# A change to a kernel

A Trainium2 kernel in raw Bass. Each change is traced through the code before it is run; then its result is given, and at the end why.

## The inputs

From the reference program:

~~~python
kernel_name = 'mk_hybrid_d2_jaxref_r8_174a96'
~~~

The reference program's inputs, by name, type and shape:

~~~text
L0_attn_a_x: float32 [2, 1024, 128]
L0_attn_a_Wq: float32 [1024, 128]
L0_attn_a_Wk: float32 [256, 128]
L0_attn_a_Wv: float32 [256, 128]
L0_attn_a_Wo: float32 [128, 1024]
L0_attn_a_qA: float32 [8, 128]
L0_attn_a_qB: float32 [1024, 8]
L0_attn_a_kA: float32 [8, 128]
L0_attn_a_kB: float32 [256, 8]
L0_attn_a_vA: float32 [8, 128]
L0_attn_a_vB: float32 [256, 8]
L0_attn_a_oA: float32 [8, 1024]
L0_attn_a_oB: float32 [128, 8]
L0_attn_b_Wq: float32 [128, 128]
L0_attn_b_bq: float32 [128]
L0_attn_b_Wk: float32 [128, 128]
L0_attn_b_bk: float32 [128]
L0_attn_b_Wv: float32 [128, 128]
L0_attn_b_bv: float32 [128]
L0_attn_b_Wo: float32 [128, 128]
L0_attn_b_bo: float32 [128]
L0_ffn_gate_query: float32 [16, 128]
L0_ffn_log_temp: float32 []
L0_ffn_w1: float32 [16, 128, 512]
L0_ffn_b1: float32 [16, 512]
L0_ffn_w2: float32 [16, 512, 128]
L0_ffn_b2: float32 [16, 128]
L1_attn_a_Wq: float32 [128, 128]
L1_attn_a_Wk: float32 [128, 128]
L1_attn_a_Wv: float32 [128, 128]
L1_attn_a_Wo: float32 [128, 128]
L1_attn_b_time_decay: float32 [128]
L1_attn_b_time_first: float32 [128]
L1_attn_b_time_mix_k: float32 [1, 1, 128]
L1_attn_b_time_mix_v: float32 [1, 1, 128]
L1_attn_b_time_mix_r: float32 [1, 1, 128]
L1_attn_b_W_key: float32 [128, 128]
L1_attn_b_W_value: float32 [128, 128]
L1_attn_b_W_receptance: float32 [128, 128]
L1_attn_b_W_output: float32 [128, 128]
L1_ffn_ln1_w: float32 [128]
L1_ffn_c_attn_w: float32 [128, 384]
L1_ffn_c_proj_w: float32 [128, 128]
L1_ffn_ln2_w: float32 [128]
L1_ffn_router_w: float32 [128, 8]
L1_ffn_w1: float32 [128, 2048]
L1_ffn_w2: float32 [2048, 128]
~~~

## The kernel

This version passes the check below. Parts that the changes do not touch are left out, as marked.

~~~python
from contextlib import ExitStack, contextmanager
import concourse.bass as bass
from concourse import mybir
import numpy as np
F32 = mybir.dt.float32
U32 = mybir.dt.uint32
BF16 = mybir.dt.bfloat16
F32R = mybir.dt.float32r
ALU = mybir.AluOpType
ACT = mybir.ActivationFunctionType
AX = mybir.AxisListType.X
P = 128
B, T = 2, 1024
NT = T // P
TT = B * NT
N = B * T
HALF = 512
MASKED = -1.0e30
NQ, NKV, HD, RANK = 16, 4, 64, 8
REP = NQ // NKV
LORA_SCALE = 16 / RANK
NH, HD8 = 16, 8
L0B_SCALE = 1.0 / np.sqrt(HD8 * 2.0) / 1.5
E0, DFF0, CAP, SINK = 16, 512, 32, 6
POOL_SLOTS = 3
LN_SERIES = 0.01
E1, F1, TOPK = 8, 256, 2
# ... lines 28 to 34 stand in the diff
        if self.names[name] > 1:
            name = f"{name}_{self.names[name]}"
        return self.ctx.enter_context(self.nc.sbuf_tensor(name, shape, dt))
@contextmanager
def phase(S, n_sems):
    sems = S.pool[:n_sems]
    with S.nc.Block() as block:
        yield block, sems
    nums = [s.num for s in sems]
    S.nc.multi_engine_barrier(list(S.nc.engines), sems_to_clear=range(min(nums), max(nums) + 1))
class Chain:
    def __init__(self, eng, sem):
        self.eng, self.sem, self.n = eng, sem, 0
# ... lines 48 to 51 left out
    def wait(self):
        self.eng.wait_ge(self.sem, self.n)
    def link(self, ins):
        self.mark(ins)
        self.wait()
def load(S, pairs):
    with phase(S, 1) as (block, (landed,)):
        @block.sync
        def _(sp):
            for dst, src in pairs:
                sp.dma_start(dst, src).then_inc(landed, 16)
            sp.wait_ge(landed, 16 * len(pairs))
def layer_norm(S, src, wcol=None):
# ... lines 65 to 90 left out
        def _(act):
            act.wait_ge(var_ready, 1)
            act.activation(S.rstd[:], S.rstd[:], ACT.Sqrt).then_inc(std_ready, 1)
            for g in range(TT // 4):
                act.wait_ge(tp_ready, g + 1)
                act.activation(S.XTf[:, g * HALF:(g + 1) * HALF], S.PS[:, g % 2, :], ACT.Copy,
                               scale=1.0 if wcol is None else wcol).then_inc(tp_read, 1)
class Unit:
    def __init__(self, chains, dst, bias=None, add_scale=None, rows=P, func=None, scale=None,
                 row_bias=None):
        self.chains, self.dst, self.bias, self.add_scale, self.rows = chains, dst, bias, add_scale, rows
        self.func, self.scale, self.row_bias = func, scale, row_bias
def products(S, units):
    on_dve = [u.add_scale is not None or u.row_bias is not None or (n % 2 == 0 and u.func is None) for n, u in enumerate(units)]
    before = [sum(on_dve[:n + 1]) for n in range(len(units))]
    def used(u):
        return max(sl.stop for sl, _ in u.chains)
    with phase(S, 3) as (block, (bank_ready, dve_read, act_read)):
# ... lines 109 to 121 left out
        def _(dve):
            for n, u in enumerate(units):
# ... lines 124 to 126 left out
                bank = S.PS[0:u.rows, n % 4, 0:used(u)]
                if u.add_scale is not None:
                    dve.scalar_tensor_tensor(u.dst, bank, u.add_scale, u.dst, ALU.mult, ALU.add).then_inc(dve_read, 1)
                elif u.row_bias is not None:
                    dve.tensor_tensor(u.dst.rearrange("p (t c) -> p t c", c=P), bank.rearrange("p (t c) -> p t c", c=P),
                                      u.row_bias.unsqueeze(1).to_broadcast([P, HALF // P, P]), ALU.add).then_inc(dve_read, 1)
                elif u.scale is not None:
                    dve.tensor_scalar(u.dst, bank, u.scale, None, ALU.mult).then_inc(dve_read, 1)
                elif u.bias is not None:
                    dve.tensor_scalar(u.dst, bank, u.bias, None, ALU.add).then_inc(dve_read, 1)
                else:
                    dve.tensor_copy(u.dst, bank).then_inc(dve_read, 1)
        @block.scalar
        def _(act):
            for n, u in enumerate(units):
# ... lines 142 to 144 left out
                bank = S.PS[0:u.rows, n % 4, 0:used(u)]
                act.activation(u.dst, bank, u.func or (ACT.Identity if u.bias is not None else ACT.Copy),
                               bias=u.bias if u.bias is not None else 0.0,
                               scale=u.scale if u.scale is not None else 1.0).then_inc(act_read, 1)
def channel_units(S, w, dst, src=None, bias=None, func=None, scale=None):
    src = S.XTf if src is None else src
    return [Unit([(slice(0, HALF), [(w, src[:, n * HALF:(n + 1) * HALF])])], dst[:, n * HALF:(n + 1) * HALF],
                 bias=bias, func=func, scale=scale) for n in range(N // HALF)]
def token_units(S, w, dst, src=None, add_scale=None, bias=None):
    src = S.XTf if src is None else src
    units = []
    for g in range(TT // 4):
        chains = [(slice(k * P, (k + 1) * P), [(src[:, (4 * g + k) * P:(4 * g + k + 1) * P], w)]) for k in range(4)]
        units.append(Unit(chains, dst[:, 4 * g:4 * g + 4, :].rearrange("p t c -> p (t c)"), add_scale=add_scale,
                          row_bias=bias))
    return units
def units_of(nk):
    out = []
    for side in range(2):
        js = range(4 * side, 4 * side + 4)
        for kt in range(nk(js[-1])):
            out.append((side, kt, P * next(n for n, j in enumerate(js) if nk(j) > kt)))
    return out
# ... lines 168 to 291 stand in the diff
            def scores(e):
# ... lines 293 to 428 stand in the diff
                        t0 = NT * b + 4 * side
# ... lines 430 to 472 stand in the diff
        def _(pe):
            for g in range(TT // 4):
                for k in range(4):
                    m = pe.transpose(S.PS[:, g, k * P:(k + 1) * P], AO[:, 4 * g + k, :], S.ident[:])
                m.then_inc(turned, 1)
        @block.vector
        def _(dve):
            for g in range(0, TT // 4, 2):
                dve.wait_ge(turned, g + 1)
                dve.tensor_copy(OT[:, g * HALF:(g + 1) * HALF], S.PS[:, g, :]).then_inc(dve_read, 1)
        @block.scalar
        def _(act):
            for g in range(1, TT // 4, 2):
                act.wait_ge(turned, g + 1)
                act.activation(OT[:, g * HALF:(g + 1) * HALF], S.PS[:, g, :], ACT.Copy).then_inc(act_read, 1)
def narrow_attention(S, Q, K, V, nk, tri, use_max):
# ... lines 489 to 504 stand in the diff
def split_b(t):
    return t.rearrange("p (b t) -> p b t", b=B)
RING = 18
def wide_heads(S, Kh, Kl, V, OT):
    PS, total = S.PS, B * REP * NT
    late = 2
    def item(s):
        ps, k = divmod(s, NT)
        return 2 * (ps // 2) + k % 2, 4 * (ps % 2) + k // 2
    with phase(S, 10) as (block, (rows_ready, max_done, exp_done, inv_done, normed, turned, act_copied, dve_copied, pv_done, o_read)):
        def scores(s):
            return PS[:, 2 * (s % 2):2 * (s % 2) + 2, :].rearrange("p a c -> p (a c)")
        @block.tensor
        def _(pe):
            for s in range(total + NT + late + 1):
                if s < total:
                    hh, j = item(s)
                    q, b = S.Qw[:, hh, j * P:(j + 1) * P], hh // REP
                    if s >= 2:
                        pe.wait_ge(exp_done, s - 1)
                    for c0 in (0, HALF):
# ... lines 526 to 529 left out
                if 0 <= t < total:
                    ps, kt = divmod(t, NT)
# ... lines 532 to 541 left out
                if 0 <= v < total:
                    ps, kt = divmod(v, NT)
# ... lines 544 to 592 left out
        def _(pool):
            for s in range(total):
                pool.wait_ge(inv_done, s + 1)
                pool.tensor_scalar(S.Pr[:, s % RING, :], S.Pr[:, s % RING, :], S.rinv4[:, s % 4:s % 4 + 1], None,
                                   ALU.mult).then_inc(normed, 1)
def attention_l0a(S, D):
    with ExitStack() as ctx:
        outer, S.ctx = S.ctx, ctx
        V = S.sb("l0a_v", [P, B, NT, HD])
        Kh, Kl = S.sb("l0a_kh", [P, B, T], F32R), S.sb("l0a_kl", [P, B, T], F32R)
        S.Qw = S.sb("l0a_qw", [P, B * REP, T], F32R)
        S.nmax4, S.rsum4, S.rinv4 = (S.sb(f"l0a_{x}", [P, 4]) for x in ("nmax", "rsum", "rinv"))
# ... lines 605 to 610 left out
        with S.nc.Fori(0, NKV) as g:
# ... lines 612 to 618 left out
            with ExitStack() as S.ctx:
                t_cos, t_sin = S.sb("l0a_tc", [P, 2, HALF]), S.sb("l0a_ts", [P, 2, HALF])
                t_sum, t_hi = S.sb("l0a_sum", [P, 2, HALF]), S.sb("l0a_hi", [P, 2, HALF], F32R)
                jobs = []
                for b in range(B):
                    heads = [(slice(HD * (h % 2), HD * (h % 2 + 1)), S.Qw[0:HD, REP * b + h, :], S.Qw[HD:P, REP * b + h, :])
# ... lines 625 to 646 left out
        S.ctx = outer
def rope_project(S, x, jobs, cosT, sinT, t_cos, t_sin, t_sum, t_hi):
    units = [(job, n) for job in jobs for n in range(T // HALF)]
    with phase(S, 6) as (block, (bank_ready, bank_read, summed, hi_done, lo_done, copied)):
        @block.tensor
        def _(pe):
            for u, ((b, w, ws, scale, targets), n) in enumerate(units):
                if u >= 2:
                    pe.wait_ge(bank_read, 2 * (u - 1))
                xn = x[:, b, n * HALF:(n + 1) * HALF]
                pe.matmul(S.PS[:, 2 * (u % 2), :], w, xn, start=True, stop=True)
                pe.matmul(S.PS[:, 2 * (u % 2) + 1, :], ws, xn, start=True, stop=True).then_inc(bank_ready, 1)
# ... lines 659 to 680 left out
        def _(pool):
            for u, ((b, w, ws, scale, targets), n) in enumerate(units):
                pool.wait_ge(bank_read, 2 * (u + 1))
                if u >= 2:
                    pool.wait_ge(lo_done, u - 1)
                    pool.wait_ge(copied, u - 1)
                pool.tensor_tensor(t_sum[:, u % 2, :], t_cos[:, u % 2, :], t_sin[:, u % 2, :], ALU.add).then_inc(summed, 1)
        @block.scalar
        def _(act):
            for u, ((b, w, ws, scale, targets), n) in enumerate(units):
                act.wait_ge(summed, u + 1)
                act.activation(t_hi[:, u % 2, :], t_sum[:, u % 2, :], ACT.Copy, scale=scale).then_inc(hi_done, 1)
                for ch, hi, lo in targets:
                    ins = act.activation(hi[:, n * HALF:(n + 1) * HALF], t_sum[ch, u % 2, :], ACT.Copy, scale=scale)
                ins.then_inc(copied, 1)
def moe_l0(S, D):
    with ExitStack() as ctx:
        outer, S.ctx = S.ctx, ctx
        tA, dA = S.sb("snk_t", [P, NT, B * E0]), S.sb("snk_d", [P, NT, B * E0])
        R = B * E0
# ... lines 701 to 719 left out
        PS = S.PS
        with phase(S, 9) as (block, (lg, dve_done, to_act, from_act, tp, bc, spread, columns, landed)):
# ... lines 722 to 779 left out
            def _(dve):
# ... lines 781 to 789 left out
                def wide(x):
# ... lines 791 to 890 left out
            def _(pool):
                for s in range(NS - POOL_SLOTS, NS):
                    pool.tensor_scalar(OHT[:, s, :], S.iota[:], idxc[:, s:s + 1], gc[:, s:s + 1],
                                       ALU.is_equal, ALU.mult)
# ... lines 895 to 904 left out
        units = []
# ... lines 906 to 913 left out
        S.ctx = outer
def attention_l0b(S, D):
    with ExitStack() as ctx:
        outer, S.ctx = S.ctx, ctx
        Q, K, V = (S.sb(f"l0b_{x}", [P, N]) for x in "qkv")
        w, bias = S.w["L0_attn_b"], S.b_rows
        with ExitStack() as S.ctx:
# ... lines 921 to 924 left out
            chunks = [(QKt[:, i, NT * b:NT * (b + 1), :], (Q, K)[i][:, b * T:(b + 1) * T]) for i in range(2) for b in range(B)]
            with phase(S, 9) as (block, (squared, summed, rooted, inverse, done, divided, turned, copied, halved)):
# ... lines 927 to 938 left out
                def _(dve):
                    ch = Chain(dve, done)
                    def total(c):
# ... lines 942 to 945 left out
                    for c, (x, out) in enumerate(chunks):
# ... lines 947 to 951 left out
                        heads = x.rearrange("p t (h e) -> p t h e", e=HD8)
# ... lines 953 to 965 left out
                def _(pool):
                    pool.tensor_scalar(half_bo[:], bias[:, 3, :], 0.5, None, ALU.mult).then_inc(halved, 1)
                    pool.wait_ge(halved, 1)
                    pool.tensor_tensor(S.X[:], S.X[:], half_bo[:].unsqueeze(1).to_broadcast([P, TT, P]), ALU.add)
        S.ctx = ctx
        OT = narrow_attention(S, Q, K, V, lambda j: j + 1, "diag", False)
        products(S, token_units(S, w["o"], S.X, src=OT, add_scale=0.5))
        S.ctx = outer
def attention_l1a(S, D):
    with ExitStack() as ctx:
        outer, S.ctx = S.ctx, ctx
        Q, K, V = (S.sb(f"l1a_{x}", [P, N]) for x in "qkv")
# ... lines 978 to 982 left out
        S.ctx = outer
def block_l1(S, D):
    with ExitStack() as ctx:
        outer, S.ctx = S.ctx, ctx
# ... lines 987 to 989 left out
            def _(dve):
                dve.tensor_copy(Y[:], S.XN[:]).then_inc(copied, 1)
        layer_norm(S, Y, wcol=S.ln1[:])
# ... lines 993 to 1000 left out
        S.ctx = ctx
        layer_norm(S, Y, wcol=S.ln2[:])
# ... lines 1003 to 1005 left out
            def _(dve):
                dve.tensor_tensor(S.X[:], S.X[:], Y[:], ALU.add).then_inc(added, 1)
        S.ctx = outer
def moe_l1(S, D, Y):
# ... lines 1010 to 1015 left out
    PS = S.PS
# ... lines 1017 to 1021 left out
        def _(sp):
            load_pair(sp, 0, 0, first)
            sp.wait_ge(first, 32)
        psr = PS[:, 0, 0:TT * E1].rearrange("p (t e) -> p t e", e=E1)
        @block.tensor
        def _(pe):
            for t in range(TT):
                m = pe.matmul(psr[:, t, :], S.XTf[:, t * P:(t + 1) * P], S.w["router"], start=True, stop=True)
            m.then_inc(routed, 1)
        @block.scalar
        def _(act):
            act.wait_ge(shifted, 1)
            act.activation(ex[:], lo[:], ACT.Exp).then_inc(exped, 1)
# ... lines 1035 to 1064 left out
            def _(sp):
                load_pair(sp, 1, body * 2 + 1, landed)
                sp.wait_ge(y_ready, 8)
                load_pair(sp, 0, body * 2 + 2, following)
                sp.wait_ge(landed, 32)
                sp.wait_ge(following, 32)
# ... lines 1071 to 1112 left out
def rwkv(S, D):
    with ExitStack() as ctx:
        outer, S.ctx = S.ctx, ctx
# ... lines 1116 to 1118 left out
        K, V, R = (S.sb(f"rw_{x}", [P, N]) for x in "kvr")
# ... lines 1120 to 1135 left out
            def _(act):
                act.activation(wdec[:], S.tdecay[:], ACT.Exp).then_inc(to_act, 1)
# ... lines 1138 to 1140 left out
            def _(act):
                for i in range(3):
                    act.activation(split_b(mixes[i]), Xs[:, :, 1:T1], ACT.Copy, scale=S.tmix[:, i:i + 1]).then_inc(scaled, 1)
            @block.vector
            def _(dve):
                for i in range(3):
                    dve.wait_ge(scaled, i + 1)
                    out = split_b(mixes[i])
                    dve.scalar_tensor_tensor(out, Xs[:, :, 0:T], om[:, i:i + 1], out, ALU.mult, ALU.add)
        products(S, [unit for name, dst, src in (("k", K, mix), ("v", V, A), ("r", R, Bc))
                     for unit in channel_units(S, S.w["rwkv"][name], dst, src=src, func=ACT.Sigmoid if name == "r" else None)])
# ... lines 1152 to 1205 left out
        S.ctx = outer
SQUARES = ["l0b_q", "l0b_k", "l0b_v", "l0b_o", "l1a_q", "l1a_k", "l1a_v", "l1a_o", "c_proj",
           "rw_k", "rw_v", "rw_r", "rw_o"]
PACKED = [(n, P) for n in SQUARES + ["ident", "hidden", "hidden_t", "group", "ones"]] + [
    ("c_attn", 3 * P), ("router", E1), ("gq", E0), ("ln1", 1), ("ln2", 1), ("tmix", 3),
    ("tdecay", 1), ("tfirst", 1), ("iota", T), ("tokid", NT)]
def program(nc, D, out, layers=range(8)):
    with ExitStack() as ctx:
        S = Stage(nc, ctx)
        S.X, S.XN = S.sb("x_res", [P, TT, P]), S.sb("x_norm", [P, TT, P])
        S.XTf = S.sb("x_norm_t", [P, N])
        S.stats, S.mv, S.rstd = S.sb("ln_stats", [P, TT, 6]), S.sb("ln_mv", [P, TT, 2]), S.sb("ln_rstd", [P, TT])
        S.PS = ctx.enter_context(nc.psum_tensor("psum_banks", [P, 8, HALF], F32))
        packed, c0, at = S.sb("packed", [P, sum(w for _, w in PACKED)]), 0, {}
        for name, w in PACKED:
            at[name], c0 = packed[:, c0:c0 + w], c0 + w
        S.ident, S.group, S.ones, S.iota, S.tokid = (at[x] for x in ("ident", "group", "ones", "iota", "tokid"))
        S.ln1, S.ln2, S.tmix, S.tdecay, S.tfirst = (at[x] for x in ("ln1", "ln2", "tmix", "tdecay", "tfirst"))
        S.gq = at["gq"]
        S.ident_b, S.ones_b, S.tri_q = (S.sb(x, [P, P], BF16) for x in ("ident_b", "ones_b", "tri_q"))
        S.tri_k = S.sb("tri_k", [P, HALF], BF16)
        S.w = {"L0_attn_b": {x: at[f"l0b_{x}"] for x in "qkvo"}, "L1_attn_a": {x: at[f"l1a_{x}"] for x in "qkvo"},
               "c_attn": at["c_attn"], "c_proj": at["c_proj"], "router": at["router"],
               "rwkv": {x: at[f"rw_{x}"] for x in "kvro"}}
        S.b_rows = S.sb("b_rows", [P, 4, P])
        S.ltemp = S.sb("ltemp", [P, 1])
        S.q_parts, S.k_parts = (nc.dram_tensor(n, (B, 3, HD8, NH, T), BF16).ap() for n in ("q_parts", "k_parts"))
# ... lines 1233 to 1237 left out
            def _(dve):
                dve.memset(S.ones_b[:], 1.0)
                dve.tensor_copy(S.ident_b[:], S.ident[:])
                dve.tensor_copy(S.tri_q[:], at["hidden"])
                dve.tensor_copy(S.tri_k.rearrange("p (r q) -> p r q", q=P), at["hidden_t"].unsqueeze(1).to_broadcast([P, 4, P]))
# ... lines 1243 to 1248 left out
            def _(sp):
                sp.dma_start(out.rearrange("(t p) c -> p t c", p=P), S.X[:]).then_inc(stored, 16)
                sp.wait_ge(stored, 16)
# ... lines 1252 to 1255 left out
    half = np.concatenate([np.arange(0, HD, 2), np.arange(1, HD, 2)])
    swap = np.concatenate([half[HD // 2:], half[:HD // 2]])
    cols = []
    for g in range(NKV):
        q, k, v = [], [], []
        for pair in range(2):
# ... lines 1262 to 1264 left out
        for order in (half, swap):
# ... lines 1266 to 1316 left out
~~~

## The check

Each version is built for the chip and then run in the instruction-level simulator with its race detector on. The run must end, and the outputs must be finite and agree with the reference within bounds. A version can fail by a data race, a semaphore race, a deadlock, NaN or inf, wrong values, a read of memory that it has not written, or a refusal by the build. The simulator fills memory that was never written with NaN and refuses most reads of bytes that still belong to an earlier tile.

## Change 1, to the kernel above

~~~diff
--- before.py
+++ after.py
@@ -28,7 +28,7 @@
 class Stage:
     def __init__(self, nc, ctx):
         self.nc, self.ctx = nc, ctx
-        self.pool = [ctx.enter_context(nc.semaphore(f"stage_sem{n}")) for n in range(26)]
+        self.pool = [ctx.enter_context(nc.semaphore(f"stage_sem{n}")) for n in range(27)]
         self.names = {}
     def sb(self, name, shape, dt=F32):
         self.names[name] = self.names.get(name, 0) + 1
@@ -168,124 +168,153 @@
 PBUFS, LAG = 4, 2
 def row_jobs(nk):
     if nk(NT - 1) == 1:
-        return [("window", (i,), 0) for i in range(4)]
-    wide = [("wide", (i,), j) for j in (7, 6, 5, 4) for i in range(4)]
-    small = [("two", (a, a + 1), j) for j in (3, 2) for a in (0, 2)] + [("four", (0, 1, 2, 3), j) for j in (1, 0)]
-    out = []
-    for n, job in enumerate(wide):
-        out.append(job)
-        if n % 3 == 1 and small:
-            out.append(small.pop(0))
-    return out + small
+        return [("window", (i,), side) for side in range(2) for i in range(4)], []
+    return ([("quads", (a, a + 1), 0) for a in (0, 2)] + [("pairs", (i,), 1) for i in range(4)]
+            + [(kind, (i,), j) for kind, j in (("three", 2), ("full", 3)) for i in range(4)],
+            [(kind, (i,), j) for kind, j in (("full", 4), ("full", 5), ("three", 6), ("full", 6), ("full", 7), ("tail", 7)) for i in range(4)])
 def side_jobs(ng, nu, nk, use_max, lead):
     steps = [[] for _ in range(ng * nu + LAG + 5)]
+    def spread(events, s0, n):
+        for k, e in enumerate(events):
+            steps[s0 + k * n // len(events)].append(e)
     if use_max:
-        per, last = row_jobs(nk), max(1, nu - 3)
+        first, second = row_jobs(nk)
         for g in range(ng):
-            if g < lead:
-                steps[0] += [("rows", g, job) for job in per] + [("turn", g, 0)]
+            jobs = [("rows", g, job) for job in first + second]
+            whole = ("turn", g, (0, 1))
+            if g >= lead:
+                s0 = 1 + (g - lead) * nu
+                late = 3 if g == lead and second else 0
+                spread(jobs, s0 + late, max(1, nu - 2 - late))
+                steps[s0 + max(1, nu - 3)].append(whole)
+            elif second:
+                steps[0] += jobs[:len(first)] + [("turn", g, (0,))]
+                spread(jobs[len(first):], 1, 3)
+                steps[3].append(("turn", g, (1,)))
             else:
-                s0 = 1 + (g - lead) * nu
-                for n, job in enumerate(per):
-                    steps[s0 + n * last // len(per)].append(("rows", g, job))
-                steps[s0 + last].append(("turn", g, 0))
+                steps[0] += jobs + [whole]
     units = units_of(nk)
     for g in range(ng):
         for side in range(2):
-            steps[1 + g * nu + last_unit(units, side) + LAG + 2].append(("divide", g, side))
-    return steps
-def four_heads(S, AO, nk, tri, use_max, SLOTS):
+            steps[1 + g * nu + last_unit(units, side) + LAG + 1].append(("divide", g, side))
+    return [sorted(events, key=lambda e: e[0] != "rows") for events in steps]
+def last_unit(units, side):
+    return max(u for u, x in enumerate(units) if x[0] == side)
+def four_heads(S, Q, K, V, AO, nk, tri, use_max, SLOTS):
     units, PS, nu, ng = units_of(nk), S.PS, len(units_of(nk)), B * NH // 4
     lead = 0 if not use_max else 2 if nu < 4 else 1
     steps = side_jobs(ng, nu, nk, use_max, lead)
     order = [e for events in steps for e in events]
     number = {e: n for n, e in enumerate(order)}
-    last_rows = {g: max((n for n, e in enumerate(order) if e[0] == "rows" and e[1] == g), default=-1) for g in range(ng)}
-    hpe, base, width = (1, 4, 2 * HALF) if use_max else (2, 2, HALF)
-    K = 75 if use_max else 72
+    turns = [e for e in order if e[0] == "turn"]
+    turn_at = {e: k for k, e in enumerate(turns)}
+    last_rows = {e: max(n for n in range(number[e]) if order[n][:2] == ("rows", e[1])) for e in turns}
+    pairs, ring = (2, (4, 5, 6)) if use_max else (3, (6,))
+    rows_of_stack = 75 if use_max else 72
     keys = P * nk(NT - 1)
     n_load = 4 if keys == T else 6
     total = ng * nu
+    second_batch = {(0, 1, 2)[i] if nu < 4 else (1, 4, 7)[i]: i for i in range(3)}
+    chunks = [(split_b(x)[:, b, :], dst, b) for b in range(B) for x, dst in ((Q, S.q_parts), (K, S.k_parts))]
     def masked_units(U):
         return sum(meets(units[V % nu]) for V in range(U + 1))
     def meets(unit):
         side, kt, _ = unit
         return tri == "window" or 4 * side <= kt < 4 * side + 4
-    with phase(S, 19) as (block, sems):
+    def c_landed(e):
+        return 64 * sum(f[1] % SLOTS == e[1] % SLOTS for f in turns[:turn_at[e] + 1])
+    with phase(S, 27) as (block, sems):
         (cols_ready, exp_done, masked, pv_done, evicted, job_ready, job_read, split_done, c_split, c_copied,
-         summed) = sems[:11]
-        loaded, c_loaded = sems[11:15], sems[15:19]
-        def pair(e, w):
-            m = number[e] % 2
-            return PS.rearrange("p a c -> p (a c)")[:, m * width:m * width + w]
-        def c_psum(g):
-            return pair(("turn", g, 0), 64)[0:96, :].bitcast(BF16)
+         summed, part_done, rest_dve, rest_pool, zeroed, v_ready, ones_set) = sems[:17]
+        stored, loaded, c_loaded = sems[17:19], sems[19:23], sems[23:27]
+        def spare(e, w):
+            return PS[:, ring[number[e] % len(ring)], 0:w]
+        def c_psum(e):
+            return spare(e, 64)[0:48 * len(e[2]), :].bitcast(BF16)
         def slot(g, i):
             return 4 * (g % SLOTS) + i
         @block.sync
         def _(sp):
             def load_group(g):
+                b, h0 = divmod(4 * g, NH)
                 if g >= SLOTS:
-                    sp.wait_ge(cols_ready, (g - SLOTS + 1) * nu * 4 // hpe)
-                b, h0 = divmod(4 * g, NH)
+                    sp.wait_ge(cols_ready, 2 * nu * (g - SLOTS + 1))
+                sp.wait_ge(stored[b], 16 * 6)
                 at = slice(slot(g, 0), slot(g, 0) + 4)
                 if keys == T:
                     sp.dma_start(S.Kst[0:72, at, :],
                                  S.k_parts[b, :, :, h0:h0 + 4, :].rearrange("j d h t -> (j d) h t").unsqueeze(0).to_broadcast([3, 24, 4, T])).then_inc(loaded[g % SLOTS], 16)
                 else:
                     for copy in range(3):
-                        sp.dma_start(S.Kst[24 * copy:24 * (copy + 1), at, 0:keys],
+                        sp.dma_start(S.Kst[24 * copy:24 * (copy + 1), at, :],
                                      S.k_parts[b, :, :, h0:h0 + 4, 0:keys].rearrange("j d h t -> (j d) h t")).then_inc(loaded[g % SLOTS], 16)
                 for part in range(3):
                     sp.dma_start(S.Qst[24 * part:24 * (part + 1), at, :],
                                  S.q_parts[b, part, :, h0:h0 + 4, :].unsqueeze(0).to_broadcast([3, HD8, 4, T])).then_inc(loaded[g % SLOTS], 16)
-            def load_c(g):
-                sp.wait_ge(c_copied, g + 1)
-                for part in range(3):
-                    sp.dma_start(S.Qst[72 + part:73 + part, slot(g, 0):slot(g, 0) + 4, :],
-                                 S.ct[32 * part:32 * (part + 1), g % 2, :]).then_inc(c_loaded[g % SLOTS], 16)
-            for g in range(min(SLOTS, ng)):
+            def load_c(e):
+                k, g, sides = turn_at[e], e[1], e[2]
+                w = 12 * len(sides)
+                sp.wait_ge(c_copied, k + 1)
+                for i in range(4):
+                    sp.dma_start(S.Qst[72:75, slot(g, i), HALF * sides[0]:HALF * (sides[-1] + 1)],
+                                 S.ct[w * i:w * (i + 1), k % 2, :]).then_inc(c_loaded[g % SLOTS], 16)
+            if use_max:
+                for row in range(72, 75):
+                    sp.dma_start(S.Kst[row:row + 1, :, :], S.ones_b[0:4 * SLOTS * keys // P, :]).then_inc(ones_set, 16)
+            def store_batch(b):
+                for i in range(3):
+                    for n in (2 * b, 2 * b + 1):
+                        sp.wait_ge(part_done, 2 * i + n % 2 + 6 * b + 1)
+                        sp.dma_start(chunks[n][1][b, i].rearrange("d h t -> h d t"), S.parts[:, n % 2, i, :]).then_inc(stored[b], 16)
+            store_batch(0)
+            for g in range(SLOTS):
                 load_group(g)
+            for e in turns:
+                if e[1] < lead:
+                    load_c(e)
+            store_batch(1)
             for g in range(ng):
-                if use_max:
-                    if g == 0:
-                        for early in range(lead):
-                            load_c(early)
-                    if g + lead < ng:
-                        load_c(g + lead)
+                for e in turns:
+                    if e[1] == g + lead and g + lead >= lead:
+                        load_c(e)
                 if g + SLOTS < ng:
                     load_group(g + SLOTS)
         @block.tensor
         def _(pe):
             def cols(U, i):
-                (g, u), n = divmod(U, nu), (4 * U + i) // hpe
+                (g, u), n = divmod(U, nu), (4 * U + i) // 2
                 side, kt, c0 = units[u]
                 if i == 0 and u == 0:
                     pe.wait_ge(loaded[g % SLOTS], 16 * n_load * (g // SLOTS + 1))
-                    if use_max:
-                        pe.wait_ge(c_loaded[g % SLOTS], 48 * (g // SLOTS + 1))
-                if i % hpe == 0 and n >= 2:
-                    pe.wait_ge(exp_done, n - 1)
-                m = pe.matmul(PS[:, base + n % 2 * hpe + i % hpe, c0:HALF], S.Kst[0:K, slot(g, i), kt * P:(kt + 1) * P],
-                              S.Qst[0:K, slot(g, i), side * HALF + c0:(side + 1) * HALF], start=True,
+                if i == 0 and use_max and kt == 0:
+                    pe.wait_ge(c_loaded[g % SLOTS], c_landed(next(e for e in turns if e[1] == g and side in e[2])))
+                    if U == 0:
+                        pe.wait_ge(ones_set, 48)
+                if i % 2 == 0 and n >= pairs:
+                    pe.wait_ge(exp_done, n - pairs + 1)
+                bank = 2 * (n % pairs) + i % 2
+                m = pe.matmul(PS[:, bank, c0:HALF], S.Kst[0:rows_of_stack, slot(g, i), kt * P:(kt + 1) * P],
+                              S.Qst[0:rows_of_stack, slot(g, i), side * HALF + c0:(side + 1) * HALF], start=True,
                               stop=not (use_max and meets(units[u])), skip_group_check=True)
                 if use_max and meets(units[u]):
                     c1 = HALF if tri == "window" else c0 + P
-                    m = pe.matmul(PS[:, base + n % 2 * hpe + i % hpe, c0:c1], S.ident_b[:], S.tri_k[:, 0:c1 - c0], start=False,
+                    m = pe.matmul(PS[:, bank, c0:c1], S.ident_b[:], S.tri_k[:, 0:c1 - c0], start=False,
                                   stop=True, skip_group_check=True)
-                if i % hpe == hpe - 1:
+                if i % 2:
                     m.then_inc(cols_ready, 1)
             def values(U):
                 g, u = divmod(U, nu)
                 side, kt, c0 = units[u]
                 b, h0 = divmod(4 * g, NH)
-                pe.wait_ge(exp_done, 4 * (U + 1) // hpe)
+                pe.wait_ge(exp_done, 2 * (U + 1))
+                if u == 0 and h0 == 0:
+                    pe.wait_ge(v_ready, b + 1)
                 if not use_max and meets(units[u]):
                     pe.wait_ge(masked, masked_units(U))
-                if kt == 0 and g >= 1:
-                    pe.wait_ge(evicted, 2 * (g - 1) + side + 1)
+                if kt == 0 and U:
+                    pe.wait_ge(evicted, 2 * g + side)
                 for i in range(4):
-                    m = pe.matmul(PS[32 * i:32 * (i + 1), 6 + side, c0:HALF], S.Vx[:, NT * b + kt, h0 + i, :],
+                    m = pe.matmul(PS[32 * i:32 * (i + 1), 7, c0:HALF], S.Vx[:, NT * b + kt, h0 + i, :],
                                   S.Pt[:, U % PBUFS, i, c0:HALF], start=kt == 0, stop=u == last_unit(units, side),
                                   skip_group_check=True)
                 m.then_inc(pv_done, 1)
@@ -293,136 +322,191 @@
                 _, g, (kind, heads, j) = e
                 if number[e] == 0 or order[number[e] - 1][:2] != ("rows", g):
                     pe.wait_ge(loaded[g % SLOTS], 16 * n_load * (g // SLOTS + 1))
-                where = pair(e, 2 * HALF)
-                def piece(i, jq, at, w, first):
-                    return pe.matmul(where[:, at:at + w], S.Qst[0:72, slot(g, i), jq * P:(jq + 1) * P],
-                                     S.Kst[0:72, slot(g, i), 0:w], start=first, stop=False, skip_group_check=True)
-                def hide(out, n):
-                    return pe.matmul(out, S.ident_b[:], S.tri_q[:].unsqueeze(1).to_broadcast([P, n, P]), start=False, stop=True,
-                                     skip_group_check=True)
-                if kind == "wide":
-                    w = (j + 1) * P
-                    pe.matmul(where[:, 0:HALF], S.Qst[0:72, slot(g, heads[0]), j * P:(j + 1) * P],
-                              S.Kst[0:72, slot(g, heads[0]), 0:HALF], start=True, stop=True, skip_group_check=True)
-                    pe.matmul(where[:, HALF:w], S.Qst[0:72, slot(g, heads[0]), j * P:(j + 1) * P],
-                              S.Kst[0:72, slot(g, heads[0]), HALF:w], start=True, stop=False, skip_group_check=True)
-                    m = hide(where[:, w - P:w].unsqueeze(1), 1)
-                elif kind == "two":
-                    w = (j + 1) * P
+                bank = spare(e, HALF)
+                def piece(i, jq, at, k0, k1, first):
+                    return pe.matmul(bank[:, at:at + k1 - k0], S.Qst[0:72, slot(g, i), jq * P:(jq + 1) * P],
+                                     S.Kst[0:72, slot(g, i), k0:k1], start=first, stop=False, skip_group_check=True)
+                def hide(out):
+                    return pe.matmul(out, S.ident_b[:], S.tri_q[:].unsqueeze(1).to_broadcast([P, out.shape[1], P]), start=False,
+                                     stop=True, skip_group_check=True)
+                i = heads[0]
+                if kind == "full":
+                    m = piece(i, j, 0, 0, HALF, True)
+                    if j == 3:
+                        m = hide(bank[:, 3 * P:].unsqueeze(1))
+                elif kind == "tail":
+                    piece(i, j, 0, HALF, T, True)
+                    m = hide(bank[:, 3 * P:].unsqueeze(1))
+                elif kind == "three":
+                    k0 = (j - 2) * P
+                    piece(i, j, 0, k0, k0 + 3 * P, True)
+                    m = hide(bank[:, 2 * P:3 * P].unsqueeze(1))
+                elif kind == "pairs":
+                    piece(i, 1, 0, 0, 2 * P, True)
+                    piece(i, 5, 2 * P, HALF, HALF + 2 * P, False)
+                    m = hide(bank.rearrange("p (n c) -> p n c", n=2)[:, :, P:])
+                elif kind == "quads":
                     for n, i in enumerate(heads):
-                        piece(i, j, HALF * n, w, True)
-                        m = hide(where[:, HALF * n + w - P:HALF * n + w].unsqueeze(1), 1)
-                elif kind == "four":
-                    w = (j + 1) * P
-                    by = HALF // w
-                    for n0 in range(0, 4, by):
-                        for n in range(n0, n0 + min(by, 4)):
-                            piece(heads[n], j, w * n, w, n == n0)
-                        m = hide(where[:, w * n0:w * n0 + HALF].rearrange("p (n c) -> p n c", c=w)[:, :, w - P:w], by)
+                        piece(i, 0, 2 * P * n, 0, P, n == 0)
+                        piece(i, 4, 2 * P * n + P, HALF, HALF + P, False)
+                    m = hide(bank.rearrange("p (n c) -> p n c", n=4))
                 else:
-                    for side in range(2):
-                        for n in range(4):
-                            piece(heads[0], 4 * side + n, HALF * side + P * n, P, n == 0)
-                        m = hide(where[:, HALF * side:HALF * (side + 1)].rearrange("p (n c) -> p n c", c=P), 4)
+                    for n in range(4):
+                        piece(i, 4 * j + n, P * n, 0, P, n == 0)
+                    m = hide(bank.rearrange("p (n c) -> p n c", n=4))
                 return m
             def side_job(e):
                 n = number[e]
-                if n >= 2:
-                    pe.wait_ge(job_read, n - 1)
+                if n >= len(ring):
+                    pe.wait_ge(job_read, n - len(ring) + 1)
                 if e[0] == "rows":
                     m = scores(e)
                 elif e[0] == "turn":
-                    pe.wait_ge(c_split, e[1] + 1)
-                    m = pe.transpose(c_psum(e[1]), S.cs[:, e[1] % 2].rearrange("p a j -> p (a j)"), S.ident_b[:])
+                    pe.wait_ge(c_split, turn_at[e] + 1)
+                    m = pe.transpose(c_psum(e), S.cs[:, turn_at[e] % 2, 0:48 * len(e[2])], S.ident_b[:])
                 else:
                     out = 2 * e[1] + e[2]
                     pe.wait_ge(evicted, out + 1)
                     for t in range(4):
-                        m = pe.transpose(pair(e, HALF)[:, t * P:(t + 1) * P], S.Oc[:, out % 2, t * P:(t + 1) * P], S.ident[:])
+                        m = pe.transpose(spare(e, HALF)[:, t * P:(t + 1) * P], S.Oc[:, out % 2, t * P:(t + 1) * P], S.ident[:])
                 m.then_inc(job_ready, 1)
             for s, events in enumerate(steps):
                 U = s - 1
-                for i in range(4):
-                    if 0 <= U < total:
-                        cols(U, i)
-                    if i == 1 and 0 <= U - LAG < total:
-                        values(U - LAG)
-                    if i < 3 and i < len(events):
-                        side_job(events[i])
-                for e in events[3:]:
+                mid = sum(e[0] == "rows" for e in events) // 2 if U >= 0 else 0
+                if 0 <= U < total:
+                    cols(U, 0)
+                    cols(U, 1)
+                for e in events[:mid]:
                     side_job(e)
+                if 0 <= U - LAG < total:
+                    values(U - LAG)
+                if 0 <= U < total:
+                    cols(U, 2)
+                    cols(U, 3)
+                for e in events[mid:]:
+                    side_job(e)
+        def evict(eng, V):
+            (g, u), side = divmod(V, nu), units[V % nu][0]
+            if u == last_unit(units, side):
+                out = 2 * g + side
+                eng.wait_ge(pv_done, V + 1)
+                if out >= 2:
+                    eng.wait_ge(job_read, number["divide", (out - 2) // 2, out % 2] + 1)
+                if use_max:
+                    eng.activation(S.Oc[:, out % 2, :], PS[:, 7, :], ACT.Copy).then_inc(evicted, 1)
+                else:
+                    eng.tensor_copy(S.Oc[:, out % 2, :], PS[:, 7, :]).then_inc(evicted, 1)
         @block.scalar
         def _(act):
-            for s in range(len(steps)):
+            def parts(b, i):
+                for n in (2 * b, 2 * b + 1):
+                    if i:
+                        if b == 0:
+                            act.wait_ge(rest_dve, 2 * (i - 1) + n % 2 + 1)
+                        else:
+                            act.wait_ge(rest_pool, 2 * (i - 1) + n % 2 + 1)
+                    elif b:
+                        act.wait_ge(stored[0], 16 * 6)
+                    act.activation(S.parts[:, n % 2, i, :], chunks[n][0], ACT.Copy).then_inc(part_done, 1)
+            for i in range(3):
+                parts(0, i)
+            for s in range(1, total + LAG + 2):
                 U = s - 1
-                if 0 <= U < total:
-                    side, kt, c0 = units[U % nu]
-                    if U >= PBUFS:
-                        act.wait_ge(pv_done, U - PBUFS + 1)
-                    for i in range(0, 4, hpe):
-                        n = (4 * U + i) // hpe
+                if U in second_batch:
+                    parts(1, second_batch[U])
+                for half in range(2):
+                    if U < total:
+                        side, kt, c0 = units[U % nu]
+                        if U >= PBUFS and half == 0:
+                            act.wait_ge(pv_done, U - PBUFS + 1)
+                        n = 2 * U + half
                         act.wait_ge(cols_ready, n + 1)
-                        bank = base + n % 2 * hpe
-                        act.activation(S.Pt[:, U % PBUFS, i:i + hpe, c0:HALF], PS[:, bank:bank + hpe, c0:HALF], ACT.Exp).then_inc(exp_done, 1)
-                V = U - LAG - 1
-                if 0 <= V < total:
-                    (g, u), side = divmod(V, nu), units[V % nu][0]
-                    if u == last_unit(units, side):
-                        out = 2 * g + side
-                        act.wait_ge(pv_done, V + 1)
-                        if out >= 2:
-                            act.wait_ge(job_read, number["divide", (out - 2) // 2, out % 2] + 1)
-                        act.activation(S.Oc[:, out % 2, :], PS[:, 6 + side, :], ACT.Copy).then_inc(evicted, 1)
+                        bank = 2 * (n % pairs)
+                        act.activation(S.Pt[:, U % PBUFS, 2 * half:2 * half + 2, c0:HALF], PS[:, bank:bank + 2, c0:HALF], ACT.Exp).then_inc(exp_done, 1)
+                    if use_max and half == 0 and 0 <= U - LAG < total:
+                        evict(act, U - LAG)
         @block.gpsimd
         def _(pool):
-            if not use_max:
-                for U in range(total):
-                    side, kt, c0 = units[U % nu]
-                    if meets(units[U % nu]):
-                        pool.wait_ge(exp_done, 4 * (U + 1) // hpe)
-                        block_of = S.Pt[:, U % PBUFS, :, c0:c0 + P]
-                        pool.affine_select(block_of, block_of, pattern=[[0, 4], [1, P]], compare_op=ALU.is_ge, fill=0.0, base=0,
-                                           channel_multiplier=-1).then_inc(masked, 1)
+            pool.memset(S.Vx[:], 0.0).then_inc(zeroed, 1)
+            pool.wait_ge(zeroed, 1)
+            pool.memset(S.Vx[:, :, :, HD8:HD8 + 1], 1.0)
+            for b in range(B):
+                pool.tensor_copy(S.Vx[:, NT * b:NT * (b + 1), :, 0:HD8], V[:, b].rearrange("p t (h e) -> p t h e", e=HD8)).then_inc(v_ready, 1)
+            for U in range(total):
+                if U in second_batch:
+                    i = second_batch[U]
+                    for n in (2, 3):
+                        pool.wait_ge(part_done, 6 + 2 * i + n % 2 + 1)
+                        if i < 2:
+                            x = chunks[n][0]
+                            pool.tensor_tensor(x, x, S.parts[:, n % 2, i, :], ALU.subtract).then_inc(rest_pool, 1)
+                side, kt, c0 = units[U % nu]
+                if not use_max and meets(units[U % nu]):
+                    pool.wait_ge(exp_done, 2 * (U + 1))
+                    block_of = S.Pt[:, U % PBUFS, :, c0:c0 + P]
+                    pool.affine_select(block_of, block_of, pattern=[[0, 4], [1, P]], compare_op=ALU.is_ge, fill=0.0, base=0,
+                                       channel_multiplier=-1).then_inc(masked, 1)
         @block.vector
         def _(dve):
             own = Chain(dve, split_done)
-            def parts(g):
-                x, out = S.nmax[:, g % 2].rearrange("p i j -> p (i j)"), S.cs[:, g % 2]
-                dve.wait_ge(job_read, last_rows[g] + 1)
-                own.link(dve.tensor_copy(out[:, 0, :], x))
-                own.link(dve.tensor_tensor(x, x, out[:, 0, :], ALU.subtract))
-                own.link(dve.tensor_copy(out[:, 1, :], x))
-                own.link(dve.tensor_tensor(x, x, out[:, 1, :], ALU.subtract))
-                dve.tensor_copy(out[:, 2, :], x).then_inc(c_split, 1)
-            for events in steps:
+            for i in range(2):
+                for n in range(2):
+                    dve.wait_ge(part_done, 2 * i + n + 1)
+                    x = chunks[n][0]
+                    dve.tensor_tensor(x, x, S.parts[:, n, i, :], ALU.subtract).then_inc(rest_dve, 1)
+            def split_shift(e):
+                k, g, sides = turn_at[e], e[1], e[2]
+                dve.wait_ge(job_read, last_rows[e] + 1)
+                if 1 in sides and nk(NT - 1) > 1:
+                    later = S.nmax[:, g % 2, :, 4:8]
+                    own.link(dve.tensor_tensor(later, later, S.nmax[:, g % 2, :, 8:12], ALU.min))
+                x = S.nmax[:, g % 2, :, 4 * sides[0]:4 * sides[-1] + 4]
+                out = S.cs[:, k % 2, 0:48 * len(sides)].rearrange("p (i a j) -> p i a j", i=4, a=3)
+                for a in range(2):
+                    own.link(dve.tensor_copy(out[:, :, a], x))
+                    own.link(dve.tensor_tensor(x, x, out[:, :, a], ALU.subtract))
+                dve.tensor_copy(out[:, :, 2], x).then_inc(c_split, 1)
+            for s, events in enumerate(steps):
+                V = s - 1 - LAG
+                if not use_max and 0 <= V < total:
+                    evict(dve, V)
                 for e in events:
                     n, (what, g, job) = number[e], e
                     if what == "rows":
                         kind, heads, j = job
+                        i = heads[0]
                         dve.wait_ge(job_ready, n + 1)
-                        w = (j + 1) * P
-                        if kind == "window":
-                            scores, out = pair(e, 2 * HALF).rearrange("p (j k) -> p j k", k=P), S.nmax[:, g % 2, heads[0], :]
-                        elif kind == "two":
-                            scores, out = pair(e, 2 * HALF).rearrange("p (n k) -> p n k", n=2)[:, :, 0:w], S.nmax[:, g % 2, heads[0]:heads[1] + 1, j]
+                        best = S.nmax[:, g % 2]
+                        if kind == "full":
+                            scores, out = spare(e, HALF), best[:, i, j:j + 1]
+                        elif kind == "tail":
+                            scores, out = spare(e, HALF), best[:, i, 11:12]
+                        elif kind == "three":
+                            at = j if j < 4 else j + 4
+                            scores, out = spare(e, 3 * P), best[:, i, at:at + 1]
+                        elif kind == "pairs":
+                            scores, out = spare(e, HALF).rearrange("p (n k) -> p n k", n=2), best[:, i, 1:10:8]
+                        elif kind == "quads":
+                            scores, out = spare(e, HALF).rearrange("p (m n k) -> p m n k", m=2, n=2), best[:, i:i + 2, 0:9:8]
                         else:
-                            scores = pair(e, len(heads) * w).rearrange("p (n k) -> p n k", k=w)
-                            out = S.nmax[:, g % 2, heads[0]:heads[-1] + 1, j]
+                            scores, out = spare(e, HALF).rearrange("p (n k) -> p n k", n=4), best[:, i, 4 * j:4 * j + 4]
                         dve.tensor_reduce(out, scores, AX, ALU.max, negate=True).then_inc(job_read, 1)
-                        if n == last_rows[g]:
-                            parts(g)
+                        for t in turns:
+                            if last_rows[t] == n:
+                                split_shift(t)
                     elif what == "turn":
+                        k = turn_at[e]
                         dve.wait_ge(job_ready, n + 1)
-                        if g >= 2:
-                            dve.wait_ge(c_loaded[(g - 2) % SLOTS], 48 * ((g - 2) // SLOTS + 1))
-                        dve.tensor_copy(S.ct[0:96, g % 2, :], c_psum(g)).then_inc(c_copied, 1)
-                        dve.wait_ge(c_copied, g + 1)
+                        if k >= 2:
+                            dve.wait_ge(c_loaded[turns[k - 2][1] % SLOTS], c_landed(turns[k - 2]))
+                        dve.tensor_copy(S.ct[0:48 * len(job), k % 2, :], c_psum(e)).then_inc(c_copied, 1)
+                        dve.wait_ge(c_copied, k + 1)
                         dve.sem_inc(job_read, 1)
                     else:
                         side, (b, h0) = job, divmod(4 * g, NH)
                         out = 2 * g + side
                         dve.wait_ge(job_ready, n + 1)
-                        bank = pair(e, HALF).rearrange("p (t i r) -> p t i r", i=4, r=32)
+                        bank = spare(e, HALF).rearrange("p (t i r) -> p t i r", i=4, r=32)
                         inv = S.rinv[:, out % 2]
                         dve.reciprocal(inv, bank[:, :, :, HD8]).then_inc(summed, 1)
                         dve.wait_ge(summed, out + 1)
@@ -430,43 +514,6 @@
                         dve.tensor_tensor(AO[:, t0:t0 + 4, HD8 * h0:HD8 * (h0 + 4)].rearrange("p t (i d) -> p t i d", d=HD8),
                                           bank[:, :, :, 0:HD8], inv.unsqueeze(3).to_broadcast([P, 4, 4, HD8]),
                                           ALU.mult).then_inc(job_read, 1)
-def last_unit(units, side):
-    return max(u for u, x in enumerate(units) if x[0] == side)
-def split_heads(S, jobs, V):
-    chunks = [(split_b(x)[:, b, :], dst, b) for x, dst in jobs for b in range(B)]
-    order = [(n, i) for pair in (range(0, 2), range(2, 4)) for i in range(3) for n in pair]
-    made = {ni: k + 1 for k, ni in enumerate(order)}
-    left = {ni: k + 1 for k, ni in enumerate(ni for ni in order if ni[1] < 2)}
-    with phase(S, 4) as (block, (part_done, rest_done, stored, zeroed)):
-        @block.gpsimd
-        def _(pool):
-            pool.memset(S.Vx[:], 0.0).then_inc(zeroed, 1)
-            pool.wait_ge(zeroed, 1)
-            pool.memset(S.Vx[:, :, :, HD8:HD8 + 1], 1.0)
-            for b in range(B):
-                pool.tensor_copy(S.Vx[:, NT * b:NT * (b + 1), :, 0:HD8], V[:, b].rearrange("p t (h e) -> p t h e", e=HD8))
-        @block.scalar
-        def _(act):
-            for n, i in order:
-                if i:
-                    act.wait_ge(rest_done, left[n, i - 1])
-                act.activation(S.parts[:, n, i, :], chunks[n][0], ACT.Copy).then_inc(part_done, 1)
-        @block.vector
-        def _(dve):
-            for n, i in order:
-                if i < 2:
-                    dve.wait_ge(part_done, made[n, i])
-                    xb = chunks[n][0]
-                    dve.tensor_tensor(xb, xb, S.parts[:, n, i, :], ALU.subtract).then_inc(rest_done, 1)
-        @block.sync
-        def _(sp):
-            for row in range(72, 75):
-                sp.dma_start(S.Kst[row:row + 1, :, :], S.ones_b[0:S.Kst.shape[1] * NT, :]).then_inc(stored, 16)
-            for n, i in order:
-                sp.wait_ge(part_done, made[n, i])
-                dst, b = chunks[n][1:]
-                sp.dma_start(dst[b, i].rearrange("d h t -> h d t"), S.parts[:, n, i, :]).then_inc(stored, 16)
-            sp.wait_ge(stored, 16 * (len(order) + 3))
 def turn_tokens(S, AO, OT):
     with phase(S, 3) as (block, (turned, dve_read, act_read)):
         @block.tensor
@@ -489,16 +536,12 @@
     with ExitStack() as ctx:
         outer, S.ctx = S.ctx, ctx
         SLOTS = 4 if len(units_of(nk)) < 4 else 3
-        S.Qst, S.Kst = S.sb("q_stack", [P, 4 * SLOTS, T], BF16), S.sb("k_stack", [P, 4 * SLOTS, T], BF16)
-        S.Vx = S.sb("v_ones", [P, TT, NH, 32])
+        S.Qst, S.Kst = S.sb("q_stack", [P, 4 * SLOTS, T], BF16), S.sb("k_stack", [P, 4 * SLOTS, P * nk(NT - 1)], BF16)
+        S.Vx, S.parts = S.sb("v_ones", [P, TT, NH, 32]), S.sb("parts", [P, 2, 3, T], BF16)
+        S.Pt, S.Oc, S.rinv = S.sb("probs", [P, PBUFS, 4, HALF]), S.sb("o_sum", [P, 2, HALF]), S.sb("sum_inv", [P, 2, 4, 4])
+        S.nmax, S.cs, S.ct = S.sb("neg_max4", [P, 2, 4, 12]), S.sb("c_split4", [P, 2, 96], BF16), S.sb("c_turned4", [P, 2, P], BF16)
         AO = K.rearrange("p (t c) -> p t c", c=P)
-        with ExitStack() as S.ctx:
-            S.parts = S.sb("parts", [P, 4, 3, T], BF16)
-            split_heads(S, [(Q, S.q_parts), (K, S.k_parts)], V.rearrange("p (b t c) -> p b t c", b=B, c=P))
-        with ExitStack() as S.ctx:
-            S.Pt, S.Oc, S.rinv = S.sb("probs", [P, PBUFS, 4, HALF]), S.sb("o_sum", [P, 2, HALF]), S.sb("sum_inv", [P, 2, 4, 4])
-            S.nmax, S.cs, S.ct = S.sb("neg_max4", [P, 2, 4, NT]), S.sb("c_split4", [P, 2, 3, 4 * NT], BF16), S.sb("c_turned4", [P, 2, P], BF16)
-            four_heads(S, AO, nk, tri, use_max, SLOTS)
+        four_heads(S, Q, K, V.rearrange("p (b t c) -> p b t c", b=B, c=P), AO, nk, tri, use_max, SLOTS)
         turn_tokens(S, AO, Q)
         S.ctx = outer
     return Q
~~~

### Trace

1. Hunks in order.
- Semaphore pool 26 to 27.
- `row_jobs` returns two lists of one-bank jobs. `side_jobs` spreads them, may split group 0's turn by side, and moves each divide one step earlier.
- `four_heads` takes Q, K and V and absorbs the splitting. PSUM becomes score pairs from bank 0, ring (4,5,6) or (6,), and bank 7 for both output sides. There are 27 semaphores and two store batches through `S.parts[P,2,3,T]`.
- PE: new waits and job kinds. ACT or DVE evicts. Pool fills `Vx` and subtracts for batch 1.
- DVE: `nmax` is 12 wide, `cs` has order (i,a,j), and `ct` goes out in four DMAs per turn.
- `split_heads` is removed. `Kst` narrows to `P * nk(NT - 1)`, and all tiles share one context.

2. Semaphores. The unpack is 17 + 2 + 4 + 4 = 27, equal to `phase(S, 27)` and the pool. `range(26)` would have been short; `range(27)` closes this.

3. Batch counts. `chunks` is Q0, K0, Q1, K1. ACT increments `part_done` to 1..6 for batch 0 and 7..12 for batch 1. The store wait `2 * i + n % 2 + 6 * b + 1` gives 1..6 and 7..12. DVE raises `rest_dve` to 1..4, and ACT waits 1,2 for i=1 and 3,4 for i=2. Pool waits 7,8, then 9,10, then 11,12. Are `parts` slots reused too early? `act.wait_ge(stored[0], 16 * 6)` covers all six stores, and the `rest_dve` waits cover DVE's reads.

4. Can AO, which aliases K, be overwritten early? Divide of group 0 writes token tiles 0..3, K's batch 0. Its PE transpose follows `loaded`, which follows `stored[0]` = 96, hence all six ACT parts. Groups 4..7 write batch 1, and `load_group(4)` waits `stored[1]`. Closed.

5. Does SP block in `store_batch(1)`? Take nu=12, SLOTS=3. ACT emits batch 1 at U=1,4,7. Units 0..7 need group 0 and its two turns, both sent before that batch. Pool subtracts i=0 at U=1 and i=1 at U=4; ACT needs them at U=4 and U=7. In the non-max case Pool's mask of U=3 needs `exp_done` 8, already given. With nu=2, SLOTS=4, the parts come at U=0,1,2; groups 0 and 1 have their shifts and U=4 first needs group 2. Group 4's rows at step 5 need `cols_ready` 4 from U=0 and U=1. No cycle.

6. Turn order. For nu=12, group 0 has 14 first jobs and turn (0,) at step 0, the other 24 over steps 1..3 and turn (1,) at step 3. Group 1's rows run over steps 4..10 and its turn is at step 10. Could the turn come before its last rows? `sorted(events, key=lambda e: e[0] != "rows")` puts rows first. For nu=2 the rows are at s0 and the turn at s0+1.

7. Could `c_loaded[0] >= 64` be met by turn 1's increments? Turn 1's DMAs wait `c_copied` 2, which follows PE's step 3 transpose, after PE passed 64 at U=0. DVE's 64 wait at k=2 comes later, with the first turn already landed. PE asks 128 at U=4. Group 3 shares the slot but loads its shift only from its own later turn. The two sides' DMAs write disjoint columns of rows 72..74.

8. Row maxima. quads fill entries 0 and 8; pairs 1 and 9; three/j=2 fills 2; full/j=3 fills 3. For j=4..7, the first 512 keys fill 4..7, and the rest fill 8, 9, 10 and 11. The `ALU.min` of negated maxima combines matching columns. three/j=6 covers keys 512..895. In quads only the first piece has start=True; the rest meet clear bits and overwrite, as the Trainium skill's PSUM page states, and `hide` adds once. Full/j=4 never sets stop, and that page gives `last_mm` no observable effect; printed pieces outside `hide`'s columns were in that state before.

9. Turn layout. `cs` holds 48 or 96 columns in order i,a,j. Each head's 12 or 24 `ct` rows are a,j, so the linear order matches `Qst[72:75]`, with j and query along the row: 12*128 = 3*512 and 24*128 = 3*1024. The shapes differ on the two sides, as in the earlier [1,4,1024] from [32,128], though there are now three destination partitions. Both retain partitions in dim 0 as written. `cs` slot k%2 is rewritten after DVE processed turn k-2.

10. PSUM. With max, scores use banks 0..3 and the ring 4..6; without, 0..5 and 6. `exp_done, n - pairs + 1` frees the right pair, and `job_read, n - len(ring) + 1` the right spare. Bank 7: values(U) with kt=0 waits `evicted` 2g+side, the preceding output. ACT evicts V in the step where U=V+2, and PE wants it one step later, after scores needing only the first half of exp V+2. DVE's evict precedes its events. Oc reuse waits divide(out-2): for nu=2 that divide is at step out+2 and the evict at out+3. No cycle or collision.

11. `Vx` readiness. The ones-column memset has no increment; the following Pool copy increments `v_ready`. Could PE read the column early? Each Q7 core takes its share of instructions in sequence and completion joins all eight, by the Trainium skill's GPSIMD page, so the copy's completion covers the memset. The overlapping zero fill has its own `zeroed` wait. `h0 == 0` at u=0 waits v_ready 1, then 2.

12. Rows 72..74 of `Kst`: three DMAs, `ones_set` 48 before U=0. Sizes are 96*128 = 12*1024, or 16*128 for the narrow case. The old name K for 75 became `rows_of_stack`, so the tensor K is not shadowed.

13. Space, causal case in bytes. Globals: X, XN, XTf 24576; LN tiles 576; packed 3751*4 = 15004; bf16 masks 1792; b_rows 2048; ltemp 4; sum 44000. Q, K, V 24576. New tiles: 24576+24576+32768+12288+32768+4096+128+384+384+512 = 132480. Total 201056, against about 208 KiB. An additional Y of 8192 would give 209248, still inside by about 3600. The callers' omitted allocations keep this from being exact.

14. Nothing fails. The riskiest new access is the divide's write into K while splitting overlaps; the `stored[b]` wait in `load_group` closes it. Residual risk lies in space with omitted tiles and in the detector's treatment of the `Vx` ones column. The forecast is a pass.

Verdict before the run: it passes the check (chance of passing: 77 in 100).

### Result

The version passed the check. It also gave the right result on a Trainium2 chip.

## Why change 1 passed

A near version failed with a semaphore race:

~~~text
SemaphoreRace: Pool (I-9483) drains, which waits for semaphore $118 stage_sem18 to reach 192, the software DGE's count for the DMAs it queued on it, but the semaphore is at 96 after being decremented or cleared without a dma_reset: on hardware Pool is still waiting (dma_reset the semaphore before clearing it).
~~~

From that version to this one (the hunks that bear on the fault; 3 others are left out):

~~~diff
--- before.py
+++ after.py
@@ -234,8 +234,4 @@
         def slot(g, i):
             return 4 * (g % SLOTS) + i
-        def store_part(eng, n, i):
-            dst, b = chunks[n][1:]
-            eng.wait_ge(part_done, 6 * (n // 2) + 2 * i + n % 2 + 1)
-            eng.dma_start(dst[b, i].rearrange("d h t -> h d t"), S.parts[:, n % 2, i, :]).then_inc(stored[b], 16)
         @block.sync
         def _(sp):
@@ -266,7 +262,10 @@
                 for row in range(72, 75):
                     sp.dma_start(S.Kst[row:row + 1, :, :], S.ones_b[0:4 * SLOTS * keys // P, :]).then_inc(ones_set, 16)
-            for i in range(3):
-                for n in range(2):
-                    store_part(sp, n, i)
+            def store_batch(b):
+                for i in range(3):
+                    for n in (2 * b, 2 * b + 1):
+                        sp.wait_ge(part_done, 2 * i + n % 2 + 6 * b + 1)
+                        sp.dma_start(chunks[n][1][b, i].rearrange("d h t -> h d t"), S.parts[:, n % 2, i, :]).then_inc(stored[b], 16)
+            store_batch(0)
             for g in range(SLOTS):
                 load_group(g)
@@ -274,4 +273,5 @@
                 if e[1] < lead:
                     load_c(e)
+            store_batch(1)
             for g in range(ng):
                 for e in turns:
@@ -438,5 +441,4 @@
                             x = chunks[n][0]
                             pool.tensor_tensor(x, x, S.parts[:, n % 2, i, :], ALU.subtract).then_inc(rest_pool, 1)
-                        store_part(pool, n, i)
                 side, kt, c0 = units[U % nu]
                 if not use_max and meets(units[U % nu]):
~~~

The easiest break was moving the part stores into the long phase. Every printed DMA of the change is issued by `sp`; `store_batch(1)` waits `part_done` 7..12 and sends six stores to `stored[1]`. The printed Pool block computes only.

In the near version, `store_part(pool, n, i)` made batch 1's six stores software-DGE DMAs. `stored = sems[17:19]`, so `stored[1]` is `stage_sem18`, the semaphore named. One phase gives 6 x 16 = 96. The phase's barrier ends with `sems_to_clear`, and no printed line calls `dma_reset`. A second execution of the phase, likely the second attention layer, reaches 96 again, while the software DGE's count for its queued DMAs is 192.

The rule comes from the message: reset a semaphore with `dma_reset` before clearing it if Pool queued DMAs on it. Moving the stores to `sp` removes Pool's count.

Three hunks of the difference are left out, so what they change cannot be checked here. The message names only Pool's drain and `stage_sem18`.

The trace in hindsight. The forecast was right. One detail in step 4 is wrong: it gives group 0's divides token tiles 0..3 only, but `t0 = NT * b + 4 * side` sends side 1 to tiles 4..7. Those are still K's batch 0, so the step's conclusion holds. Steps 3 and 5 carry the pass: the waits 1..6 and 7..12 match ACT's counts, and SP reaches `store_batch(1)` without a cycle. Step 4 closes the K overwrite.

The trace never asked which DGE issues the stores, or how the phase's clear treats them. That is the risk the near version exposed.

Step 13 rested on left-out allocations; the pass settles that space suffices. It also settles the detector's view of the ones column in step 11. The chip run gave the right result but does not alone prove the ordering argument there.

To carry over. When DMAs move between engines in a phase whose semaphores are cleared and reused, check whether any now sits on Pool: per the message, its software-DGE count outlives a clear without `dma_reset`.
